# A change to a kernel

A Trainium2 kernel in Tile for eight cores. Each change is traced through the code before it is run; then its result is given, and at the end why.

## The inputs

From the reference program:

~~~python
kernel_name = 'mk_adaln_d1_jaxref_r8_efa4a6'
~~~

The reference program's inputs, by name, type and shape, before any split over the cores:

~~~text
L0_attn_x: bfloat16 [2, 1024, 256]
L0_attn_g_norm: bfloat16 [256]
L0_attn_Wq: bfloat16 [256, 2048]
L0_attn_Wkv: bfloat16 [256, 256]
L0_attn_Wout: bfloat16 [2048, 256]
L0_attn_g_out: bfloat16 [256]
L0_ffn_router_w: bfloat16 [8, 256]
L0_ffn_w1: bfloat16 [8, 352, 256]
L0_ffn_w2: bfloat16 [8, 256, 176]
L0_c: bfloat16 [2, 256]
L0_wmod: bfloat16 [256, 1536]
~~~

## The kernel

This version passes the check below.

~~~python
import concourse.tile as tile
import concourse.bass as bass
from concourse import mybir
from concourse.masks import make_identity
BF = mybir.dt.bfloat16
F16 = mybir.dt.float16
F32 = mybir.dt.float32
U32 = mybir.dt.uint32
AF = mybir.ActivationFunctionType
OP = mybir.AluOpType
AX = mybir.AxisListType
ET = mybir.EngineType
_ALL = ("core_a", "core_b", "hbm")
GROUPS = [list(range(8))]
def input_shard_spec():
    return {
        "L0_attn_x": (None, _ALL, None),
        "L0_ffn_w1": (_ALL, None, None),
        "L0_ffn_w2": (_ALL, None, None),
    }
def kernel(tc, ins, outs):
    nc = tc.nc
    from contextlib import ExitStack
    with ExitStack() as ctx:
        sb = ctx.enter_context(tc.sbuf_pool(name="sb", bufs=1))
        wk = ctx.enter_context(tc.sbuf_pool(name="wk", bufs=2))
        dram = ctx.enter_context(tc.tile_pool(name="dram", bufs=1, space=bass.MemoryType.DRAM))
        psS = ctx.enter_context(tc.psum_pool(name="psS", bufs=3))
        psO = ctx.enter_context(tc.psum_pool(name="psO", bufs=2))
        psM = ctx.enter_context(tc.psum_pool(name="psM", bufs=3))
        modd = dram.tile([4, 2, 256], F32, name="modd")
        every = [sb.tile([128, 8, 258], F16, name=f"every{b}") for b in range(2)]
        W1 = sb.tile([128, 4, 1408], BF, name="W1")
        W2d = dram.tile([8, 2, 88, 256], BF, name="W2d")
        fall = [sb.tile([128, 8, 258], BF, name="fall0")]
        fhalf = [sb.tile([64, 8, 256], BF, name=f"fhalf{i}") for i in range(2)]
        fslow = [sb.tile([128, 8, 256], BF, name=f"fslow{b}") for b in range(2)]
        cc = ctx.enter_context(tc.collective(
            replica_groups=GROUPS, sems=9,
            shared_outs=[every[0][:], every[1][:], W1[:], W2d[:], fall[0][:], *(t[:] for t in fhalf), fslow[0][:], fslow[1][:]]))
        _body(tc, nc, ins, outs[0], sb, wk, psS, psO, psM, every, W1, W2d, modd, fall, fhalf, fslow, cc)
def _body(tc, nc, ins, out, sb, wk, psS, psO, psM, every, W1, W2d, modd, fall, fhalf, fslow, cc):
    from contextlib import ExitStack
    order = ExitStack()
    order.enter_context(tc.manual_schedule(engines={ET.PE, ET.Activation, ET.DVE, ET.Pool, ET.SP}))
    x_d, wmod_d, c_d = ins["L0_attn_x"], ins["L0_wmod"], ins["L0_c"]
    V, S, G, PE = nc.vector, nc.scalar, nc.gpsimd, nc.tensor
    def pm(shape, dt=F32, name="pm"):
        return psM.tile(shape, dt, tag="pm", name=name)
    def pS(shape, dt=F32, name="s"):
        return psS.tile(shape, dt, tag="s", name=name)
    def pO(shape, dt=F32, name="o"):
        return psO.tile(shape, dt, tag="o", name=name)
    x = sb.tile([128, 2, 256], BF, name="x")
    nc.sync.dma_start(out=x[:], in_=x_d.rearrange("b p c -> p b c"))
    cT = sb.tile([128, 2, 2], BF, name="cT")
    nc.scalar.dma_start(out=cT[:], in_=c_d.rearrange("b (k p) -> p b k", p=128))
    wm0 = sb.tile([128, 2, 512], BF, name="wm0")
    wmr = wmod_d.rearrange("(k p) n -> p k n", p=128)
    for cols in (slice(256, 512), slice(0, 256)):
        nc.sync.dma_start(out=wm0[:, :, cols], in_=wmr[:, :, cols])
    gn = sb.tile([128, 2], BF, name="gn")
    nc.sync.dma_start(out=gn[:], in_=ins["L0_attn_g_norm"].rearrange("(k p) -> p k", p=128))
    wkv = sb.tile([128, 2, 256], BF, name="wkv")
    nc.sync.dma_start(out=wkv[:], in_=ins["L0_attn_Wkv"].rearrange("(k p) n -> p k n", p=128))
    wq = sb.tile([128, 2, 2048], BF, name="wq")
    wqr = ins["L0_attn_Wq"].rearrange("(k p) n -> p k n", p=128)
    for i in range(2):
        nc.sync.dma_start(out=wq[:, :, 1024 * i:1024 * i + 1024], in_=wqr[:, :, 1024 * i:1024 * i + 1024])
    w1o = sb.tile([88, 4, 256], BF, name="w1o")
    nc.sync.dma_start(out=w1o[:], in_=ins["L0_ffn_w1"][0].rearrange("(t p) c -> p t c", p=88))
    w2o = sb.tile([128, 2, 176], BF, name="w2o")
    nc.sync.dma_start(out=w2o[:], in_=ins["L0_ffn_w2"][0].rearrange("(t p) c -> p t c", p=128))
    rw8 = sb.tile([8, 256], BF, name="rw8")
    nc.sync.dma_start(out=rw8[:], in_=ins["L0_ffn_router_w"][:, :])
    go = sb.tile([128, 2], BF, name="go")
    nc.sync.dma_start(out=go[:], in_=ins["L0_attn_g_out"].rearrange("(k p) -> p k", p=128))
    dz = sb.tile([128, 512], BF, name="dz")
    V.memset(dz[:], 0.0)
    mhalf = sb.tile([128, 4], F32, name="mhalf")
    V.memset(mhalf[:], -0.5)
    send = [sb.tile([128, 258], F16, name=f"send{b}") for b in range(2)]
    for b in range(2):
        V.memset(send[b][:, 256:258], 1.0)
    warm = sb.tile([128, 1], F32, name="warm")
    S.activation(out=warm[:], in_=dz[:, 0:1], func=AF.Tanh)
    idb = sb.tile([128, 128], BF, name="idb")
    make_identity(nc, idb[:])
    idh = sb.tile([128, 128], F16, name="idh")
    V.tensor_copy(idh[:], idb[:])
    iota8 = sb.tile([128, 8], F32, name="iota8")
    G.iota(iota8[:], [[1, 8]], base=0, channel_multiplier=0, allow_small_or_imprecise_dtypes=True)
    ones = sb.tile([128, 1], BF, name="ones")
    V.memset(ones[:], 1.0)
    dps = pS([128, 512], name="dummy")
    def dummies(n, w=512):
        for _ in range(n):
            PE.matmul(dps[:, 0:w], dz[:, 0:128], dz[:, 0:w], start=True, stop=True)
    dummies(6)
    def stats(src, name):
        st = sb.tile([128, 6], F32, name="st_" + name)
        V.bn_stats(st[:], src)
        mv = sb.tile([128, 2], F32, name="mv_" + name)
        V.bn_aggr(mv[:], st[:])
        return mv
    def rsq(out_ap, src, eps):
        n = src.shape[-1]
        e = wk.tile([128, n], F32, name="rsq_e", bufs=6)
        V.tensor_scalar(e[:], src, eps, None, OP.add)
        G.tensor_tensor(out_ap, e[:], mhalf[:, 0:n], OP.pow)
    r1 = [sb.tile([128, 1], F32, name=f"r1_{b}") for b in range(2)]
    xc = [sb.tile([128, 256], F32, name=f"xc{b}") for b in range(2)]
    st0 = sb.tile([128, 6], F32, name="st_h1_0")
    V.bn_stats(st0[:], x[:, 0, :])
    th = sb.tile([128, 2, 2], F32, name="th")
    S.activation(out=th[:], in_=cT[:], func=AF.Tanh, scale=0.5)
    chc = sb.tile([128, 2, 2], F32, name="chc")
    V.tensor_scalar(chc[:], cT[:], 0.5, None, OP.mult)
    mv0 = sb.tile([128, 2], F32, name="mv_h1_0")
    V.bn_aggr(mv0[:], st0[:])
    sc = sb.tile([128, 2, 2], F16, name="sc")
    V.scalar_tensor_tensor(sc[:], th[:], 1.0, chc[:], OP.add, OP.mult)
    rsq(r1[0][:], mv0[:, 1:2], 1e-5)
    V.tensor_scalar(xc[0][:], x[:, 0, :], mv0[:, 0:1], None, OP.subtract)
    def mod_mm(dst, b, w, col):
        for k in range(2):
            PE.matmul(dst, sc[:, b, k:k + 1].to_broadcast([128, 128]), w[:, k, col:col + dst.shape[-1]],
                      start=(k == 0), stop=(k == 1))
    CA = [None, None]
    SA = [None, None]
    for b in range(2):
        al = pO if b == 0 else pS
        CA[b] = al([128, 256], name=f"ca{b}")
        mod_mm(CA[b][:], b, wm0, 256)
        SA[b] = al([128, 256], name=f"sa{b}")
        mod_mm(SA[b][:], b, wm0, 0)
    dummies(6, 256)
    xnT = [[sb.tile([128, 128], F16, name=f"xnT{b}{k}") for k in range(2)] for b in range(2)]
    epsk = [sb.tile([128, 1], F32, name=f"epsk{b}") for b in range(2)]
    epsq = [sb.tile([128, 1], F32, name=f"epsq{b}") for b in range(2)]
    r2 = [sb.tile([128, 1], F32, name=f"r2_{b}") for b in range(2)]
    z = [sb.tile([128, 256], F32, name=f"z{b}") for b in range(2)]
    hh = [sb.tile([128, 256], F32, name=f"h{b}") for b in range(2)]
    hs = [sb.tile([128, 1], F32, name=f"hs{b}") for b in range(2)]
    xn = [sb.tile([128, 256], F16, name=f"xn{b}") for b in range(2)]
    def z_op(b):
        V.scalar_tensor_tensor(z[b][:], CA[b][:], 1.0, xc[b][:], OP.add, OP.mult)
    def h_op(b):
        V.scalar_tensor_tensor(hh[b][:], z[b][:], r1[b][:], SA[b][:], OP.mult, OP.add, accum_out=hs[b][:])
    def hs_op(b):
        V.tensor_scalar(hs[b][:], hs[b][:], 1.0 / 256, None, OP.mult)
    def xn_op(b):
        V.tensor_scalar(xn[b][:], hh[b][:], hs[b][:], None, OP.subtract)
    gnf = sb.tile([128, 2], F32, name="gnf")
    def xnT_op(b):
        tp = [pm([128, 128], F16, name=f"xnT_ps{k}") for k in range(2)]
        for k in range(2):
            PE.transpose(tp[k][:], xn[b][:, k * 128:(k + 1) * 128], idh[:])
        S.activation(out=xnT[b][0][:], in_=tp[0][:], func=AF.Copy, scale=gnf[:, 0:1])
        V.tensor_scalar(xnT[b][1][:], tp[1][:], gnf[:, 1:2], None, OP.mult)
    def h_stats(b):
        h_stats2(b, stats(hh[b][:], f"h2_{b}"))
    def h_stats2(b, mv):
        rsq(r2[b][:], mv[:, 1:2], 1e-5)
        V.tensor_scalar(epsk[b][:], mv[:, 1:2], 1e-5, 6.25e-14, OP.add, OP.mult)
        V.tensor_scalar(epsq[b][:], mv[:, 1:2], 1e-5, 2.0 ** -12 * 1e-12, OP.add, OP.mult)
    KV = [None, None]
    RK = [sb.tile([128, 1], F32, name=f"rk{b}") for b in range(2)]
    ssk = [sb.tile([128, 1], F32, name=f"ssk{b}") for b in range(2)]
    kn = [sb.tile([128, 128], F16, name=f"kn{b}") for b in range(2)]
    def kv_mm(b):
        KV[b] = pm([128, 256], name="kv_ps")
        for k in range(2):
            PE.matmul(KV[b][:], xnT[b][k][:], wkv[:, k, :], start=(k == 0), stop=(k == 1))
        sqk = sb.tile([128, 128], F32, name=f"sqk{b}")
        S.activation(out=sqk[:], in_=KV[b][:, 0:128], func=AF.Square, scale=0.25, accum_out=ssk[b][:])
    def v_op(b):
        V.tensor_scalar(send[b][:, 128:256], KV[b][:, 128:256], r2[b][:], None, OP.mult)
    ok = sb.tile([128, 48], F32, name="ok")
    def k_check(b):
        V.scalar_tensor_tensor(send[b][:, 257:258], ssk[b][:], RK[b][:], RK[b][:], OP.mult, OP.mult)
    def q_check(b, j, ss, r):
        c = ok[:, 16 * b + 4 * j:16 * b + 4 * j + 4]
        G.tensor_tensor(c, ss, r, OP.mult)
        G.tensor_tensor(c, c, r, OP.mult)
    def kn_op(b):
        V.tensor_scalar(kn[b][:], KV[b][:, 0:128], RK[b][:], None, OP.mult)
    def kT_op(b):
        kt = pm([128, 128], F16, name="kT_ps")
        PE.transpose(kt[:], kn[b][:], idh[:])
        V.tensor_copy(send[b][:, 0:128], kt[:])
    def head_send(b):
        cc.remote_dma_broadcast_einops(every[b][:], send[b][:], remote_sem=cc.sems[b], repeat="R p f -> S p R f")
        cc.wait_inc(cc.sems[b], 16, acquire=[every[b][:]])
    qT = [[sb.tile([128, 4, 128], F16, name=f"qT{b}{j}") for j in range(4)] for b in range(2)]
    def q_mm(b, j, alloc):
        qp = alloc([128, 4, 128], name="q_ps")
        for k in range(2):
            PE.matmul(qp[:], xnT[b][k][:], wq[:, k, j * 512:(j + 1) * 512], start=(k == 0), stop=(k == 1))
        return qp
    def q_rest(b, j, qp):
        sq = wk.tile([128, 4, 128], F32, name="sq")
        S.activation(out=sq[:], in_=qp[:], func=AF.Square, scale=0.25)
        yield
        yield
        ss = wk.tile([128, 4], F32, name="ss", bufs=4)
        V.tensor_reduce(ss[:], sq[:], axis=AX.X, op=OP.add)
        yield
        r = wk.tile([128, 4], F32, name="rq", bufs=4)
        rsq(r[:], ss[:], epsq[b][:])
        q_check(b, j, ss[:], r[:])
        yield
        yield
        yield
        yield
        qn = wk.tile([128, 4, 128], F16, name="qn", bufs=3)
        V.tensor_tensor(qn[:], qp[:], r[:].unsqueeze(2).to_broadcast([128, 4, 128]), OP.mult)
        yield
        yield
        tp = pm([128, 4, 128], F16, name="qT_ps")
        for h in range(4):
            PE.transpose(tp[:, h, :], qn[:, h, :], idh[:])
        yield
        V.tensor_copy(qT[b][j][:], tp[:])
        yield
    def q_chunk(b, j):
        qp = q_mm(b, j, pm)
        yield
        yield from q_rest(b, j, qp)
    def run(g, n=99):
        for _ in range(n):
            if next(g, 0) == 0:
                return
    st1 = sb.tile([128, 6], F32, name="st_h1_1")
    V.bn_stats(st1[:], x[:, 1, :])
    z_op(0)
    mv1 = sb.tile([128, 2], F32, name="mv_h1_1")
    V.bn_aggr(mv1[:], st1[:])
    h_op(0)
    rsq(r1[1][:], mv1[:, 1:2], 1e-5)
    V.tensor_copy(gnf[:], gn[:])
    hs_op(0)
    V.tensor_scalar(xc[1][:], x[:, 1, :], mv1[:, 0:1], None, OP.subtract)
    xn_op(0)
    sth = sb.tile([128, 6], F32, name="st_h2_0")
    V.bn_stats(sth[:], hh[0][:])
    xnT_op(0)
    mvh = sb.tile([128, 2], F32, name="mv_h2_0")
    V.bn_aggr(mvh[:], sth[:])
    z_op(1)
    h_stats2(0, mvh)
    kv_mm(0)
    q0 = q_mm(0, 0, pO)
    ss = sb.tile([128, 4], F32, name="ss0")
    sq = sb.tile([128, 4, 128], F32, name="sq0")
    rq = sb.tile([128, 4], F32, name="rq0")
    qn = sb.tile([128, 4, 128], F16, name="qn0")
    for h in range(4):
        S.activation(out=sq[:, h, :], in_=q0[:, h, :], func=AF.Square, scale=0.25, accum_out=ss[:, h:h + 1])
    rsq(RK[0][:], ssk[0][:], epsk[0][:])
    v_op(0)
    rsq(rq[:, 0:2], ss[:, 0:2], epsq[0][:])
    kn_op(0)
    k_check(0)
    rsq(rq[:, 2:4], ss[:, 2:4], epsq[0][:])
    kT_op(0)
    head_send(0)
    q1 = q_mm(0, 1, pO)
    w1t = sb.tile([128, 2, 352], BF, name="w1t")
    w2t = sb.tile([88, 2, 256], BF, name="w2t")
    W2 = sb.tile([128, 11, 256], BF, name="W2")
    rwT = sb.tile([128, 2, 8], BF, name="rwT")
    p1 = pm([128, 2, 352], BF, name="w1_ps")
    for k in range(2):
        for t in range(4):
            PE.transpose(p1[:, k, t * 88:(t + 1) * 88], w1o[:, t, k * 128:(k + 1) * 128], idb[0:88, 0:88])
    def q0_norm(i):
        V.tensor_tensor(qn[:, 2 * i:2 * i + 2, :], q0[:, 2 * i:2 * i + 2, :],
                        rq[:, 2 * i:2 * i + 2].unsqueeze(2).to_broadcast([128, 2, 128]), OP.mult)
        qt0 = pm([128, 2, 128], F16, name="qT_ps")
        for h in range(2):
            PE.transpose(qt0[:, h, :], qn[:, 2 * i + h, :], idh[:])
        return qt0
    q1r = q_rest(0, 1, q1)
    run(q1r, 1)
    qt0 = q0_norm(0)
    S.activation(out=w1t[:], in_=p1[:], func=AF.Copy)
    p2 = pm([88, 2, 256], BF, name="w2_ps")
    for t in range(2):
        for hh_ in range(2):
            PE.transpose(p2[:, t, hh_ * 128:(hh_ + 1) * 128], w2o[:, hh_, t * 88:(t + 1) * 88], idb[:])
    V.tensor_copy(qT[0][0][:, 0:2, :], qt0[:])
    S.activation(out=w2t[:], in_=p2[:], func=AF.Copy)
    rt = pm([128, 2, 8], BF, name="rw_ps")
    for k in range(2):
        PE.transpose(rt[:, k, :], rw8[:, k * 128:(k + 1) * 128], idb[0:8, 0:8])
    S.activation(out=rwT[:], in_=rt[:], func=AF.Copy)
    qt0 = q0_norm(1)
    q_check(0, 0, ss[:], rq[:])
    V.tensor_copy(qT[0][0][:, 2:4, :], qt0[:])
    run(q1r, 3)
    h_op(1)
    run(q1r, 1)
    hs_op(1)
    xn_op(1)
    wm1 = sb.tile([128, 2, 1024], BF, name="wm1")
    V.memset(wm1[0:1, 0, 0:1], 0.0)
    nc.sync.dma_start(out=wm1[:], in_=wmr[:, :, 512:1536])
    cc.remote_dma_broadcast_einops(
        W1[:].rearrange("p a (r i) -> p a r i", r=8), w1t[:].rearrange("p k (a i) -> p (k a) i", a=2),
        remote_sem=cc.sems[2], repeat="R p a i -> S p a R i")
    cc.remote_dma_broadcast_einops(
        W2d[:], w2t[:], remote_sem=cc.sems[3], repeat="R p t h -> S R t p h")
    cc.wait_inc(cc.sems[2], 16, acquire=[W1[:]])
    def head_b():
        xnT_op(1)
        yield
        h_stats(1)
        yield
        yield
        kv_mm(1)
        yield
        yield
        rsq(RK[1][:], ssk[1][:], epsk[1][:])
        yield
        yield
        v_op(1)
        k_check(1)
        yield
        kn_op(1)
        yield
        yield
        kt = pm([128, 128], F16, name="kT_ps")
        PE.transpose(kt[:], kn[1][:], idh[:])
        yield
        yield
        V.tensor_copy(send[1][:, 0:128], kt[:])
        head_send(1)
        V.tensor_copy(wo[0:1, 0, 0:1], send[1][0:1, 0:1])
        nc.sync.dma_start(out=wo[:], in_=ins["L0_attn_Wout"].rearrange("(k p) n -> p k n", p=128))
        yield
    wo = sb.tile([128, 16, 256], BF, name="wo")
    esel = sb.tile([128, 1408], F16, name="esel")
    wpad = [sb.tile([128, 128], F16, name=f"wpad{b}") for b in range(2)]
    def esel_prep():
        for b in range(2):
            G.memset(wpad[b][:], 0.0)
        G.memset(esel[:], 1.0)
        for _ in range(8):
            yield
        G.affine_select(out=esel[:], in_=esel[:], pattern=[[1, 1408]], compare_op=OP.is_ge, fill=0.0, base=0, channel_multiplier=-176)
        for _ in range(8):
            yield
        G.affine_select(out=esel[:], in_=esel[:], pattern=[[-1, 1408]], compare_op=OP.is_ge, fill=0.0, base=175, channel_multiplier=176)
        yield
    W2g = sb.tile([128, 11, 256], F16, name="W2g")
    def w2_scale():
        for m in range(11):
            G.tensor_tensor(W2g[:, m, :], W2[:, m, :], GB[:, 1, :], OP.mult)
            yield
    MR = sb.tile([128, 4, 2, 256], F32, name="MR")
    G1, GB, SB, CB = (MR[:, v, :, :] for v in range(4))
    def mod_late():
        col = pm([128, 4, 2, 2], name="col")
        mms = [(v, k, kc) for v in range(4) for k in range(2) for kc in range(2)]
        for v, k, kc in mms:
            c0 = (0, 768, 256, 512)[v] + 128 * k
            PE.matmul(col[:, v, :, k], wm1[:, kc, c0:c0 + 128], sc[:, :, kc],
                      start=((v, k, kc) == mms[0]), stop=((v, k, kc) == mms[-1]), skip_group_check=True)
            if k == 1 and kc == 1 and v in (0, 1, 2):
                yield
        yield
        yield
        f = sb.tile([128, 4, 2, 2], F32, name="fs_f")
        u = sb.tile([128, 2, 2, 2], F32, name="fs_u")
        V.tensor_scalar(u[:], col[:, 0:2], -0.25, 0.25, OP.max, OP.min)
        s = sb.tile([128, 2, 2, 2], F32, name="fs_s")
        V.tensor_scalar(s[:], col[:, 0:2], 0.0, 0.5, OP.is_ge, OP.mult)
        V.tensor_tensor(u[:], col[:, 0:2], u[:], OP.subtract)
        V.tensor_copy(f[:, 2, :, :], col[:, 2, :, :])
        V.tensor_scalar(f[:, 3, :, :], col[:, 3, :, :], 1.0, None, OP.add)
        yield
        V.scalar_tensor_tensor(f[:, 0:2], s[:], -0.25, u[:], OP.add, OP.add)
        yield
        V.tensor_tensor(f[:, 0, :, :], f[:, 0, :, :], go[:].unsqueeze(1).to_broadcast([128, 2, 2]), OP.mult)
        yield
        hi = sb.tile([128, 16], F16, name="fs_hi")
        V.tensor_copy(hi[:], f[:].rearrange("p v b k -> p (v b k)"))
        yield
        lo = sb.tile([128, 16], F16, name="fs_lo")
        V.tensor_tensor(lo[:], f[:].rearrange("p v b k -> p (v b k)"), hi[:], OP.subtract)
        yield
        yield
        m = pm([16, 128], name="m1")
        PE.matmul(m[:], hi[:], idh[:], start=True, stop=False)
        PE.matmul(m[:], lo[:], idh[:], start=False, stop=True)
        yield
        rows = sb.tile([16, 128], F32, name="rows")
        V.tensor_copy(rows[:], m[:])
        nc.sync.dma_start(out=modd[:].rearrange("v b (k c) -> (v b k) c", k=2), in_=rows[:])
        nc.sync.dma_start(out=MR[:], in_=modd[:].unsqueeze(0).to_broadcast([128, 4, 2, 256]))
        yield
    def w2_load():
        cc.wait_inc(cc.sems[3], 16, acquire=[W2d[:]])
        nc.sync.dma_start(out=W2[:], in_=W2d[:].rearrange("r t p h -> (r t p) h").rearrange("(m q) h -> q m h", q=128))
        yield
    OT = [sb.tile([128, 16, 128], F16, name=f"OT{b}") for b in range(2)]
    Y = [None, None]
    def outproj(b, heads):
        for h in heads:
            PE.matmul(Y[b][:], OT[b][:, h, :], wo[:, h, :], start=(h == 0), stop=(h == 15))
    def group_norm(g, o, on):
        i = 2 * (g % 2)
        rl = wk.tile([128, 2, 1], F32, name="rl")
        V.reciprocal(rl[:], o[:, :, 128:129])
        V.tensor_tensor(on[:, i:i + 2, :], o[:, :, 0:128], rl[:].to_broadcast([128, 2, 128]), OP.mult)
    def group_post(b, g, o, on):
        yield
        group_norm(g, o, on)
        yield
        if g % 2 == 0 and not (b == 1 and g == 6):
            return
        hs_ = range(4) if g != 7 or b == 0 else range(2, 4)
        if b == 1 and g == 6:
            hs_ = range(2)
        yield
        tp = pm([128, len(hs_), 128], F16, name="oT_ps")
        for a, h in enumerate(hs_):
            PE.transpose(tp[:, a, :], on[:, h, :], idh[:])
        yield
        h0 = 4 * (g // 2) + hs_[0]
        V.tensor_copy(OT[b][:, h0:h0 + len(hs_), :], tp[:])
        yield
    X1 = sb.tile([128, 2, 256], F32, name="X1")
    hT = [sb.tile([128, 2, 128], F16, name=f"hT{b}") for b in range(2)]
    wT = [sb.tile([128, 128], F16, name=f"wT{b}") for b in range(2)]
    def post_ln(b):
        y = Y[b]
        mv = stats(y[:], f"o1_{b}")
        r = sb.tile([128, 1], F32, name=f"ro1_{b}")
        rsq(r[:], mv[:, 1:2], 1e-5)
        t = wk.tile([128, 256], F32, name="t_o")
        V.scalar_tensor_tensor(t[:], y[:], mv[:, 0:1], G1[:, b, :], OP.subtract, OP.mult)
        yield
        yield
        V.scalar_tensor_tensor(X1[:, b, :], t[:], r[:], x[:, b, :], OP.mult, OP.add)
        mv2 = stats(X1[:, b, :], f"o2_{b}")
        rr = sb.tile([128, 1], F32, name=f"ro2_{b}")
        rsq(rr[:], mv2[:, 1:2], 1e-5)
        t2 = wk.tile([128, 256], F32, name="t_o2")
        V.scalar_tensor_tensor(t2[:], X1[:, b, :], mv2[:, 0:1], CB[:, b, :], OP.subtract, OP.mult)
        yield
        yield
        h = wk.tile([128, 256], F16, name="h_o")
        V.scalar_tensor_tensor(h[:], t2[:], rr[:], SB[:, b, :], OP.mult, OP.add)
        yield
        yield
        tp = [pm([128, 128], F16, name=f"hT_ps{k}") for k in range(2)]
        for k in range(2):
            PE.transpose(tp[k][:], h[:, k * 128:(k + 1) * 128], idh[:])
        for k in range(2):
            S.activation(out=hT[b][:, k, :], in_=tp[k][:], func=AF.Copy)
        yield
        yield
    def router(b):
        lp = pm([128, 8], name="lg_ps")
        for k in range(2):
            PE.matmul(lp[:], hT[b][:, k, :], rwT[:, k, :], start=(k == 0), stop=(k == 1))
        yield
        m8 = wk.tile([128, 8], F32, name="m8")
        i8 = wk.tile([128, 8], U32, name="i8")
        V.max_with_indices(m8[:], i8[:], lp[:])
        d = wk.tile([128, 1], F32, name="dlt")
        V.tensor_tensor(d[:], m8[:, 0:1], m8[:, 1:2], OP.subtract)
        i8f = wk.tile([128, 2], F32, name="i8f")
        V.tensor_copy(i8f[:], i8[:, 0:2])
        tt = wk.tile([128, 1], F32, name="tt")
        S.activation(out=tt[:], in_=d[:], func=AF.Tanh, scale=0.5)
        yield
        e1 = wk.tile([128, 8], F32, name="e1")
        V.tensor_scalar(e1[:], iota8[:], i8f[:, 0:1], 0.25, OP.is_equal, OP.mult)
        e2 = wk.tile([128, 8], F32, name="e2")
        V.tensor_scalar(e2[:], iota8[:], i8f[:, 1:2], 0.25, OP.is_equal, OP.mult)
        ed = wk.tile([128, 8], F32, name="ed")
        V.tensor_tensor(ed[:], e1[:], e2[:], OP.subtract)
        es = wk.tile([128, 8], F32, name="es")
        V.tensor_tensor(es[:], e1[:], e2[:], OP.add)
        yield
        V.scalar_tensor_tensor(wpad[b][:, 0:8], ed[:], tt[:], es[:], OP.mult, OP.add)
        yield
        yield
        wp = pm([128, 128], F16, name="wT_ps")
        PE.transpose(wp[:], wpad[b][:], idh[:])
        yield
        V.tensor_copy(wT[b][:], wp[:])
        yield
    act = [sb.tile([128, 11, 128], BF, name=f"act{b}") for b in range(2)]
    wr = sb.tile([128, 11, 128], BF, name="wr")
    def moe_a():
        for m0, n in CH:
            wp = pm([128, 4, 128], name="w_ps")
            for i in range(n):
                PE.matmul(wp[:, i, :], esel[:, (m0 + i) * 128:(m0 + i + 1) * 128], wT[0][:],
                          start=(i == 0), stop=(i == n - 1), skip_group_check=True)
            for j0 in range(m0, m0 + n, 2):
                c = min(2, m0 + n - j0)
                gu = pm([128, 2, 2, 128], name="gu_ps")
                for a in range(2):
                    for i in range(c):
                        for k in range(2):
                            PE.matmul(gu[:, a, i, :], W1[:, 2 * k + a, (j0 + i) * 128:(j0 + i + 1) * 128], hT[0][:, k, :],
                                      start=(k == 0 and i == 0 and a == 0), stop=(k == 1 and i == c - 1 and a == 1),
                                      skip_group_check=True)
                yield
                if j0 == m0:
                    S.activation(out=wr[:, m0:m0 + n, :], in_=wp[:, 0:n, :], func=AF.Copy)
                t = wk.tile([128, 2, 128], F32, name="ta", bufs=3)
                S.activation(out=t[:, 0:c, :], in_=gu[:, 0, 0:c, :], func=AF.Tanh, scale=0.5)
                ub = wk.tile([128, 2, 128], BF, name="uba", bufs=3)
                S.activation(out=ub[:, 0:c, :], in_=gu[:, 1, 0:c, :], func=AF.Copy)
                yield
                s1 = wk.tile([128, 2, 128], BF, name="sa_", bufs=3)
                V.scalar_tensor_tensor(s1[:, 0:c, :], t[:, 0:c, :], 1.0, gu[:, 0, 0:c, :], OP.add, OP.mult)
                u1 = wk.tile([128, 2, 128], BF, name="ua_", bufs=3)
                G.tensor_tensor(u1[:, 0:c, :], ub[:, 0:c, :], wr[:, j0:j0 + c, :], OP.mult)
                G.tensor_tensor(act[0][:, j0:j0 + c, :], s1[:, 0:c, :], u1[:, 0:c, :], OP.mult)
    CH = [(0, 4), (4, 4), (8, 3)]
    def moe_half(b, a, m0, n, dst):
        for i in range(n):
            for k in range(2):
                PE.matmul(dst[:, i, :], W1[:, 2 * k + a, (m0 + i) * 128:(m0 + i + 1) * 128], hT[b][:, k, :],
                          start=(k == 0 and i == 0), stop=(k == 1 and i == n - 1), skip_group_check=True)
    def moe_g(b, m0, n, alloc):
        gp = alloc([128, 4, 128], name="g_ps")
        moe_half(b, 0, m0, n, gp)
        t = wk.tile([128, 4, 128], F32, name="mt", bufs=3)
        S.activation(out=t[:, 0:n, :], in_=gp[:, 0:n, :], func=AF.Tanh, scale=0.5)
        return gp, t
    def moe_u(b, m0, n, alloc):
        up = alloc([128, 4, 128], name="u_ps")
        moe_half(b, 1, m0, n, up)
        ub = wk.tile([128, 4, 128], BF, name="ub", bufs=3)
        S.activation(out=ub[:, 0:n, :], in_=up[:, 0:n, :], func=AF.Copy)
        return ub
    def moe_s(m0, n, gp, t):
        s1 = wk.tile([128, 4, 128], BF, name="s1", bufs=3)
        V.scalar_tensor_tensor(s1[:, 0:n, :], t[:, 0:n, :], 1.0, gp[:, 0:n, :], OP.add, OP.mult)
        return s1
    def moe_m(m0, n, s1, ub):
        m1 = wk.tile([128, 4, 128], BF, name="m1_", bufs=3)
        V.tensor_tensor(m1[:, 0:n, :], s1[:, 0:n, :], ub[:, 0:n, :], OP.mult)
        return m1
    def moe_w(b, m0, n, alloc):
        wp = alloc([128, 4, 128], name="w_ps")
        for i in range(n):
            PE.matmul(wp[:, i, :], esel[:, (m0 + i) * 128:(m0 + i + 1) * 128], wT[b][:],
                      start=(i == 0), stop=(i == n - 1), skip_group_check=True)
        return wp
    def down_mm(b, y2, m0, n):
        w = W2g if b else W2
        for m in range(m0, m0 + n):
            PE.matmul(y2[:], act[b][:, m, :], w[:, m, :], start=(m == 0), stop=(m == 10))
    fins = [sb.tile([128, 258], BF, name="fin0")]
    def guard():
        for b in range(2):
            V.tensor_copy(ok[:, 32 + 8 * b:40 + 8 * b], every[b][:, :, 257])
            yield
        V.tensor_scalar(ok[:], ok[:], 4.0, None, OP.is_le)
        yield
        V.memset(fins[0][:, 257:258], 0.0)
        V.tensor_reduce(fins[0][:, 256:257], ok[:], axis=AX.X, op=OP.min)
        yield
    def fin_send(b, fin, dst, sem):
        cc.remote_dma_broadcast_einops(dst[:], fin[:], remote_sem=sem, repeat="R p f -> S p R f")
        cc.wait_inc(sem, 16, acquire=[dst[:]])
        nc.sync.dma_start(out=out[b].rearrange("(r p) c -> p r c", p=128), in_=dst[:, :, 0:256])
    def fin_op(b, y2):
        if b:
            fh = sb.tile([128, 256], BF, name="finh")
            for i in range(2):
                rows = slice(64 * i, 64 * i + 64)
                V.tensor_tensor(fh[rows, :], y2[rows, :], X1[rows, b, :], OP.add)
                sem = cc.sems[5 if i == 0 else 8]
                cc.remote_dma_broadcast_einops(fhalf[i][:], fh[rows, :], remote_sem=sem, repeat="R p f -> S p R f")
                cc.wait_inc(sem, 16, acquire=[fhalf[i][:]])
            for i in range(2):
                nc.sync.dma_start(out=out[b].rearrange("(r i p) c -> i p r c", i=2, p=64)[i], in_=fhalf[i][:])
        else:
            fin = fins[b]
            t = wk.tile([128, 256], F32, name="t_f")
            V.tensor_tensor(t[:], y2[:], GB[:, b, :], OP.mult)
            V.tensor_tensor(fin[:, 0:256], t[:], X1[:, b, :], OP.add)
            fin_send(b, fin, fall[b], cc.sems[4 + b])
    steps = [(b, g, j) for b in range(2) for g in range(8) for j in range(4)]
    N = len(steps)
    P = [None] * N
    def qk(i):
        b, g, j = steps[i]
        s = pS([128, 2, 2, 128], name="s")
        for u in range(2):
            PE.matmul(s[:, u, :, :], every[b][:, 2 * j + u, 0:128], qT[b][g // 2][:, 2 * (g % 2):2 * (g % 2) + 2, :],
                      start=(u == 0), stop=(u == 1), skip_group_check=True)
        p = wk.tile([128, 2, 2, 128], BF, name="p", bufs=4)
        S.activation(out=p[:], in_=s[:], func=AF.Exp)
        P[i] = p
    def chain(*gs):
        for g in gs:
            yield from g
    def post_a():
        Y[0] = pm([128, 256], name="y_ps0")
        for q in range(2):
            outproj(0, range(8 * q, 8 * q + 8))
            yield
        yield from post_ln(0)
        yield from router(0)
        yield from moe_a()
    starts = {
        0: [q1r, q_chunk(0, 2), head_b()],
        6: [esel_prep(), q_chunk(0, 3)],
        8: [mod_late()],
        18: [w2_load()],
        14: [q_chunk(1, 0)],
        22: [q_chunk(1, 1)],
        30: [q_chunk(1, 2)],
        36: [post_a(), q_chunk(1, 3)],
        39: [w2_scale()],
        48: [guard()],
    }
    active = []
    qk(0)
    qk(1)
    o = None
    for i in range(N):
        b, g, j = steps[i]
        if i + 2 < N:
            qk(i + 2)
        if j == 0:
            o = pO([128, 2, 129], name="o")
        for u in range(2):
            for h in range(2):
                PE.matmul(o[:, h, :], P[i][:, u, h, :], every[b][:, 2 * j + u, 128:257],
                          start=(j == 0 and u == 0 and h == 0), stop=(j == 3 and u == 1 and h == 1),
                          skip_group_check=True)
        if j == 3:
            if g % 2 == 0:
                on = wk.tile([128, 4, 128], F16, name="on")
            active.insert(0, group_post(b, g, o, on))
        active += starts.get(i, [])
        for f in list(active):
            if next(f, 0) == 0:
                active.remove(f)
    dps2 = pS([128, 512], name="dummy2")
    def dummies2(n, w=512):
        for _ in range(n):
            PE.matmul(dps2[:, 0:w], dz[:, 0:128], dz[:, 0:w], start=True, stop=True)
    last, *others = active
    run(last, 2)
    Y[1] = pS([128, 256], name="y_ps1")
    outproj(1, range(9))
    run(last, 1)
    outproj(1, range(9, 14))
    run(last)
    outproj(1, range(14, 16))
    ln = post_ln(1)
    run(ln, 1)
    for f in others:
        run(f)
    y2a = pO([128, 256], name="y2_ps")
    down_mm(0, y2a, 0, 11)
    dummies2(5)
    run(ln, 5)
    fin_op(0, y2a)
    run(ln)
    rt = router(1)
    run(rt, 4)
    (a0, n0), (a1, n1), (a2, n2) = CH
    g0 = moe_g(1, a0, n0, pS)
    u0 = moe_u(1, a0, n0, pS)
    g1 = moe_g(1, a1, n1, pS)
    u1 = moe_u(1, a1, n1, pO)
    s0 = moe_s(a0, n0, *g0)
    run(rt)
    g2 = moe_g(1, a2, n2, pO)
    def w_rows(m0, n):
        wp = moe_w(1, m0, n, pm)
        wrb = wk.tile([128, 4, 128], BF, name="wrb", bufs=3)
        S.activation(out=wrb[:, 0:n, :], in_=wp[:, 0:n, :], func=AF.Copy)
        return wrb
    def act_op(m0, n, m, w):
        V.tensor_tensor(act[1][:, m0:m0 + n, :], m[:, 0:n, :], w[:, 0:n, :], OP.mult)
    w0 = w_rows(a0, n0)
    u2 = moe_u(1, a2, n2, pS)
    w1 = w_rows(a1, n1)
    w2 = w_rows(a2, n2)
    m0_ = moe_m(a0, n0, s0, u0)
    s1_ = moe_s(a1, n1, *g1)
    m1_ = moe_m(a1, n1, s1_, u1)
    act_op(a0, n0, m0_, w0)
    bad = sb.tile([128, 1], BF, name="bad")
    okr = sb.tile([128, 1], F32, name="okr")
    V.tensor_reduce(okr[:], fall[0][:, :, 256], axis=AX.X, op=OP.min)
    s2_ = moe_s(a2, n2, *g2)
    V.tensor_scalar(bad[:], okr[:], 1.0, None, OP.is_lt)
    act_op(a1, n1, m1_, w1)
    m2_ = moe_m(a2, n2, s2_, u2)
    act_op(a2, n2, m2_, w2)
    y2 = pS([128, 256], name="y2_ps")
    down_mm(1, y2, 0, 8)
    nbad = pm([1, 1], name="nbad")
    PE.matmul(nbad[:], bad[:], ones[:], start=True, stop=True)
    down_mm(1, y2, 8, 3)
    nbi = sb.tile([1, 1], mybir.dt.int32, name="nbi")
    V.tensor_copy(nbi[:], nbad[:])
    fin_op(1, y2)
    order.close()
    rv = nc.values_load(nbi[0:1, 0:1], min_val=0, max_val=128)
    def slow_attention(b):
        for h in range(16):
            sp = [pS([128, 4, 128], name="s") for _ in range(2)]
            m2 = wk.tile([128, 2], F32, name="sl_m2")
            for u in range(2):
                PE.matmul(sp[u][:], qT[b][h // 4][:, h % 4, :], every[b][:, 4 * u:4 * u + 4, 0:128], start=True, stop=True)
                V.tensor_reduce(m2[:, u:u + 1], sp[u][:], axis=AX.XY, op=OP.max)
            nm = wk.tile([128, 1], F32, name="sl_nm")
            V.tensor_tensor(nm[:], m2[:, 0:1], m2[:, 1:2], OP.max)
            V.tensor_scalar(nm[:], nm[:], -1.0, None, OP.mult)
            p = wk.tile([128, 8, 128], F16, name="sl_p")
            l2 = wk.tile([128, 2], F32, name="sl_l2")
            for u in range(2):
                S.activation(out=p[:, 4 * u:4 * u + 4, :], in_=sp[u][:], func=AF.Exp, bias=nm[:], accum_out=l2[:, u:u + 1])
            rl = wk.tile([128, 1], F32, name="sl_rl")
            V.tensor_tensor(rl[:], l2[:, 0:1], l2[:, 1:2], OP.add)
            V.reciprocal(rl[:], rl[:])
            tp = pm([128, 8, 128], F16, name="sl_pT")
            for k in range(8):
                PE.transpose(tp[:, k, :], p[:, k, :], idh[:])
            pT = wk.tile([128, 8, 128], F16, name="sl_pTs")
            V.tensor_copy(pT[:], tp[:])
            o = pO([128, 128], name="sl_o")
            for k in range(8):
                PE.matmul(o[:], pT[:, k, :], every[b][:, k, 128:256], start=(k == 0), stop=(k == 7))
            on = wk.tile([128, 128], F16, name="sl_on")
            V.tensor_scalar(on[:], o[:], rl[:], None, OP.mult)
            tp2 = pm([128, 128], F16, name="sl_oT")
            PE.transpose(tp2[:], on[:], idh[:])
            V.tensor_copy(OT[b][:, h, :], tp2[:])
    with tc.If(rv > 0):
        for b in range(2):
            slow_attention(b)
            Y[b] = pm([128, 256], name="sl_y")
            outproj(b, range(16))
            run(post_ln(b))
            run(router(b))
            for m0, n in CH:
                g = moe_g(b, m0, n, pS)
                u = moe_u(b, m0, n, pS)
                w = moe_w(b, m0, n, pO)
                ms = moe_m(m0, n, moe_s(m0, n, *g), u)
                V.tensor_tensor(act[b][:, m0:m0 + n, :], ms[:, 0:n, :], w[:, 0:n, :], OP.mult)
            y2 = pO([128, 256], name="sl_y2")
            for m in range(11):
                PE.matmul(y2[:], act[b][:, m, :], W2[:, m, :], start=(m == 0), stop=(m == 10))
            t = wk.tile([128, 256], F32, name="t_f")
            V.tensor_tensor(t[:], y2[:], GB[:, b, :], OP.mult)
            fin = sb.tile([128, 256], BF, name=f"sl_fin{b}")
            V.tensor_tensor(fin[:], t[:], X1[:, b, :], OP.add)
            fin_send(b, fin, fslow[b], cc.sems[6 + b])
~~~

## The check

Each version is built for the chip and then run in the instruction-level simulator with its race detector on. The run must end, and the outputs must be finite and agree with the reference within bounds. A version can fail by a data race, a semaphore race, a deadlock, NaN or inf, wrong values, a read of memory that it has not written, or a refusal by the build. The simulator fills memory that was never written with NaN and refuses most reads of bytes that still belong to an earlier tile. Tile gives a tile its slot at its first write; tiles of one tag take their slots in the order in which the code first writes them, while other ready work may be reordered; a deadlock over slots is found when the kernel is built.

## Change 1, to the kernel above

~~~diff
--- before.py
+++ after.py
@@ -266,6 +266,9 @@
     kT_op(0)
     head_send(0)
     q1 = q_mm(0, 1, pO)
+    wm1 = sb.tile([128, 2, 1024], BF, name="wm1")
+    V.memset(wm1[0:1, 0, 0:1], 0.0)
+    nc.sync.dma_start(out=wm1[:], in_=wmr[:, :, 512:1536])
     w1t = sb.tile([128, 2, 352], BF, name="w1t")
     w2t = sb.tile([88, 2, 256], BF, name="w2t")
     W2 = sb.tile([128, 11, 256], BF, name="W2")
@@ -298,20 +301,11 @@
     qt0 = q0_norm(1)
     q_check(0, 0, ss[:], rq[:])
     V.tensor_copy(qT[0][0][:, 2:4, :], qt0[:])
-    run(q1r, 3)
     h_op(1)
-    run(q1r, 1)
+    run(q1r, 2)
     hs_op(1)
+    run(q1r, 2)
     xn_op(1)
-    wm1 = sb.tile([128, 2, 1024], BF, name="wm1")
-    V.memset(wm1[0:1, 0, 0:1], 0.0)
-    nc.sync.dma_start(out=wm1[:], in_=wmr[:, :, 512:1536])
-    cc.remote_dma_broadcast_einops(
-        W1[:].rearrange("p a (r i) -> p a r i", r=8), w1t[:].rearrange("p k (a i) -> p (k a) i", a=2),
-        remote_sem=cc.sems[2], repeat="R p a i -> S p a R i")
-    cc.remote_dma_broadcast_einops(
-        W2d[:], w2t[:], remote_sem=cc.sems[3], repeat="R p t h -> S R t p h")
-    cc.wait_inc(cc.sems[2], 16, acquire=[W1[:]])
     def head_b():
         xnT_op(1)
         yield
@@ -399,6 +393,15 @@
         V.tensor_copy(rows[:], m[:])
         nc.sync.dma_start(out=modd[:].rearrange("v b (k c) -> (v b k) c", k=2), in_=rows[:])
         nc.sync.dma_start(out=MR[:], in_=modd[:].unsqueeze(0).to_broadcast([128, 4, 2, 256]))
+        yield
+    def expert_send():
+        cc.remote_dma_broadcast_einops(
+            W1[:].rearrange("p a (r i) -> p a r i", r=8), w1t[:].rearrange("p k (a i) -> p (k a) i", a=2),
+            remote_sem=cc.sems[2], repeat="R p a i -> S p a R i")
+        yield
+        cc.remote_dma_broadcast_einops(
+            W2d[:], w2t[:], remote_sem=cc.sems[3], repeat="R p t h -> S R t p h")
+        cc.wait_inc(cc.sems[2], 16, acquire=[W1[:]])
         yield
     def w2_load():
         cc.wait_inc(cc.sems[3], 16, acquire=[W2d[:]])
@@ -617,7 +620,8 @@
     starts = {
         0: [q1r, q_chunk(0, 2), head_b()],
         6: [esel_prep(), q_chunk(0, 3)],
-        8: [mod_late()],
+        11: [mod_late()],
+        4: [expert_send()],
         18: [w2_load()],
         14: [q_chunk(1, 0)],
         22: [q_chunk(1, 1)],
~~~

### Trace

**1. The hunks in order.**
- Hunk 1: `wm1`, its one-element VectorE memset and its SP load now stand after `q1 = q_mm(0, 1, pO)`.
- Hunk 2: `run(q1r, 3); h_op(1); run(q1r, 1); hs_op(1); xn_op(1)` becomes `h_op(1); run(q1r, 2); hs_op(1); run(q1r, 2); xn_op(1)`. The old `wm1` lines, the sends of W1 and W2d and the wait on `cc.sems[2]` leave this place.
- Hunk 3: the sends and the wait become the generator `expert_send`, with a yield between the two sends.
- Hunk 4: `mod_late` (psM tiles `col` and `m1`) starts at 11 instead of 8; `expert_send` starts at 4.

**2. wm1.** `wmr` is made near the top, so the name exists. The memset writes `wm1[0:1, 0, 0:1]` and the DMA then writes the whole tile, including that element. The overlap is a write after write that Tile tracks. SBUF is a legal memory for both. The shape is [128, 2, 1024], and `wmr[:, :, 512:1536]` is [128, 2, 1024] as before. The readers are the matmuls in `mod_late`, now at i = 11 to 14, after the load in the code. The memset sits behind `kT_op(0)`'s copy on VectorE, and that copy needs only an earlier transpose. The tile count is unchanged. Closed.

**3. Do the q1r steps still add up?** Before the loop the generator gets one step plus 3 + 1 in the old text, and one plus 2 + 2 in the new: five both times. Step 1 emits the Square, step 2 nothing, step 3 the reduce into `ss`, step 4 `rsq` and `q_check`, step 5 nothing. So the first `run(q1r, 2)` emits the reduce and the second emits `rsq`. At i = 0 the generator resumes at the same yield as before.

`h_op(1)` now precedes the reduce on VectorE. It reads `z[1]` (`z_op(1)`, earlier), `r1[1]` (the Pool `pow`, earlier) and `SA[1]` (matmuls much earlier). It writes `hh[1]` and `hs[1]`, which `hs_op(1)` and then `xn_op(1)` read in that order. None of these needs a later `q1r` instruction. The Tile dependencies put waits between the same-engine accumulator write and its read. Closed.

**4. PSUM outside psM.** psS has three slots, taken first by `dps`, `CA[1]` and `SA[1]`. `qk(0)`, `qk(1)` and `qk(2)` need them freed; the last readers are `dummies`, `z_op(1)` and `h_op(1)`, all emitted before `qk(0)`. psO holds `q0` and `q1`; `o` at i = 0 uses the slot freed by `q0_norm(1)`, and `o` at i = 4 the one freed by `q1r`'s `qn` at i = 2. No line here moved past a reader. Closed.

**5. Can the later `mod_late` lock psM (three slots, one tag)?** The events, by i:
- 0: `q_chunk(0, 2)` takes its qp; `xnT_op(1)` takes two, freed by the two evacuations emitted in the same step.
- 3: `KV[1]`. 4: `q1r`'s tp, copied at 5. 6: the qp of `q_chunk(0, 3)`.
- 8: VectorE `qn` frees the first qp and `kn_op(1)` frees `KV[1]`. Only the second qp is live.
- 10: PE emits the oT tp of group 1, the qT tp of `q_chunk(0, 2)` and `kt` of `head_b`. The first two fill the pool, and `kt` must wait for a copy emitted on VectorE at 11.

Is that wait a cycle? The copy of the oT tp at 11 needs transposes that precede `kt` on PE. The VectorE work between them is `q_chunk(0, 3)`'s `rsq` add at 10, whose `ss` was reduced at 9. So VectorE reaches the copy, the slot frees and PE proceeds.

**6. Onward through col.** At 11 `mod_late` first writes `col`. The live tiles are the qp of `q_chunk(0, 3)` and `kt`; the qT tp of `q_chunk(0, 2)` is copied at 11, so `col` takes a slot. The v = 0, 1, 2 matmuls fall at 11, 12, 13 and v = 3 at 14. VectorE reads `col` at 16.
- 12: VectorE copies `kt`, freeing it.
- 14: `qn` of `q_chunk(0, 3)` frees its qp; `q_chunk(1, 0)` takes a slot. Live: `col` and that qp.
- 16: the qT tp of `q_chunk(0, 3)` takes the third slot; `col` is then read and freed. Its matmuls precede that transpose on PE.
- 18: the oT tp of group 3, copied at 19.
- 22: `m1` first, then `qn` of `q_chunk(1, 0)` frees its qp, and `q_chunk(1, 1)` takes one: at most three.
- 23: `rows` copies `m1`. 24: the qT tp of `q_chunk(1, 0)`. 26: group 5's tp. Both find room.

No first write waits on a release behind itself. Closed.

**7. Accumulation in `col`.** Only the first of the sixteen matmuls has `start`. The Trainium skill's PSUM page says such a matmul clears the bits of the whole bank over the quadrants written; the later columns then overwrite on their first visit and add on the second. Other tiles' matmuls between the yields lie in other banks, because tiles are padded to a bank. Values are unaffected by the new start.

**8. The sends.** Order in the old text: `head_send(0)`, W1, W2d, wait on `sems[2]`, then `head_send(1)`. In the new one: `head_b` reaches `head_send(1)` at i = 12 (steps 0 xnT, 1 statistics, 3 kv, 5 rsq, 7 v, 8 kn, 10 transpose, 12 send). `expert_send` issues W1 at 4, and W2d and the wait at 5. The relative order of sends and waits is therefore unchanged.

Sources: `w1t` and `w2t` are written by ScalarE before the loop and never rewritten, so a late send reads finished data. Destinations: W1 is read first in `moe_a`, after `post_a` starts at 36; W2d is read in `w2_load` at 18, behind its own wait on `sems[3]`, which follows the send at 5. Each of `sems[2]` and `sems[3]` has one send and one wait of 16, so no other increment can meet either wait.

**9. Could the moved wait hang?** The printed code does not show which engine carries `wait_inc`. Take the harsh case that it holds Pool at i = 5. Behind it stand `esel_prep`, later `rsq` pows and `q_check`. What it needs is every peer's W1 send, which each core emits at 4, before its own wait. Those sends need `w1t` and at most the head 0 exchange, and `send[0]` is likewise sent before its wait. No core's wait precedes a send that another core's same wait needs. `head_b`'s `rsq` at 5 is emitted before `expert_send` in the list. Closed.

**10. MR and the SP queue.** The `modd` store and the MR load move from 20 to 23, still behind the W2 load at 18. `G1` is first read in `post_ln(0)` at 38 and `GB` in `w2_scale` at 39, both after the MR load in the code. The DRAM write and the read of `modd` are ordered as Tile dependencies. `wo` keeps its place on SP after `wm1`. Closed.

**11. Weighing.** Every moved write stays ahead of its reader. The riskiest new access is `col` at i = 11, beside the crowded psM tag. It is closed by `V.tensor_copy(OT[b][:, h0:h0 + len(hs_), :], tp[:])` at 11, which frees a slot without needing later PE work. The remaining doubt is how the collective's helper places its waits, which is not shown. The forecast is a pass.

Verdict before the run: it passes the check (chance of passing: 91 in 100).

### Result

The version passed the check.

## Why change 1 passed

A near version deadlocked:

~~~text
concourse.bass_interp.DeadlockException: Deadlock detected!
Tile q_ps_518 (needed by I-519, InstMatmult from kernel.py::199) is waiting for a slot of tag 'pm' of pool 'psM' (bufs=3); all of that tag's slots are held by col_497, kv_ps_452, q_ps_400.
If the tiles on a line above must be live at the same time, raise bufs= for their tag or give some of them another tag.
Core 0, ins I-520, InstMatmult from kernel.py::199 deadlocked waiting for instruction I-519, InstMatmult from kernel.py::199 to start in instruction I-520
Core 0, ins I-522, InstMatmult from kernel.py::604 deadlocked waiting for instruction I-520, InstMatmult from kernel.py::199 to start in instruction I-522
[cut]
~~~

From that version to this one:

~~~diff
--- before.py
+++ after.py
@@ -621,5 +621,5 @@
         0: [q1r, q_chunk(0, 2), head_b()],
         6: [esel_prep(), q_chunk(0, 3)],
-        5: [mod_late()],
+        11: [mod_late()],
         4: [expert_send()],
         18: [w2_load()],
~~~

The most fragile place is psM: one tag, three slots, shared by `col`, the q projections and the transposes. The rule, from the checker's statement and the message, is that a tile takes its slot at first write; if, with the PE order fixed by `manual_schedule` as here, the releasing readers of all the tag's held slots stand behind the blocked PE instruction, the build finds a cycle.

The near version had `5: [mod_late()]`. At i = 5 `col` joins the qp of `q_chunk(0, 2)` (`q_ps_400`, the only earlier q projection in psM) and `KV[1]` (`kv_ps_452`), filling psM. At i = 6 `q_chunk(0, 3)` needs a fourth slot: `q_ps_518`. Its holders are released at i = 8 by `qn` and `kn_op(1)`, and at i = 10 by the `col` reads. At i = 8, however, `active.insert(0, group_post(b, g, o, on))` puts `group_norm` for group 1 first on VectorE, and it needs PV matmuls behind the blocked PE instruction. The rest of `col`'s matmuls are behind it too.

With `11: [mod_late()]`, i = 6 finds a free slot. At i = 11 the OT copy frees the slot that `kt` takes, and `V.tensor_copy(qT[b][j][:], tp[:])` of `q_chunk(0, 2)` frees one for `col`; both copies read transposes issued before `kt`. The moved `cc.wait_inc` only declares a count; it holds no engine.

On a chip. No chip run of this version is shown, and a pass in the simulator leaves that open.

The trace in hindsight. The forecast was right. Steps 5 and 6 decided it: their slot timeline matches the code and shows why `col` fits at i = 11.

Step 11 is false where it says `col` "is closed by `V.tensor_copy(OT[b][:, h0:h0 + len(hs_), :], tp[:])`". That slot goes to `kt`; `col` needs the qT copy at 11, which step 6 had named. Step 4 is wrong to list `dummies` among the last readers: its matmuls only write `dps`, which nothing reads; its conclusion about the slots stands.

Step 9 rested on a guess, the "harsh case that it holds Pool". By default `wait_inc` executes nothing; later accesses to the acquired buffers wait. That settles step 11's open doubt about the helper's waits. The pass confirms that no slot cycle exists in the build; the near run confirms that the start index of `mod_late` matters.

To carry over. When a generator that holds a PSUM tile is started at another loop index, list the tag's live tiles at each first write, and, where they hold all its slots, check that the release of one of them can run without PE work queued behind that write.
